# A change to a kernel

A Trainium2 kernel in raw Bass. Each change is traced through the code before it is run; then its result is given, and at the end why.

## The inputs

From the reference program:

~~~python
kernel_name = 'mk_rec_standalone_d1_rec_r8_2b2dd8'
_drawn_inputs = setup_inputs
def setup_inputs(seed: int=0):
    np.random.seed(seed)
    _w = jnp.asarray
    def _rec_inputs():
        import jax
        import jax.numpy as jnp
        _rk = jax.random.key(seed)
        r_features = jax.random.uniform(jax.random.fold_in(_rk, 1), (1024, 2, 5128), jnp.float32, 0.0, 1)
        r_stm = 0.00782532 + 1.00527 * jax.random.normal(jax.random.fold_in(_rk, 2), (1024, 2, 1), jnp.float32)
        return (r_features, r_stm)
    r_features, r_stm = _rec_inputs()
    def _L0_rec_setup():
        import jax, jax.numpy as jnp
        import numpy as np
        B, P, NUM_FEATURES, M = (512, 2, 5128, 512)
        key = jax.random.key(seed)
        ks = jax.random.split(key, 8)
        return {'features': jax.random.uniform(ks[0], (B, P, NUM_FEATURES), dtype=jnp.float32), 'stm': jax.random.normal(ks[1], (B, P, 1), dtype=jnp.float32), 'W_ft': jax.random.normal(ks[2], (M, NUM_FEATURES), dtype=jnp.float32) * 0.01, 'b_ft': jax.random.normal(ks[3], (M,), dtype=jnp.float32) * 0.01, 'W1': jax.random.normal(ks[4], (32, 2 * M), dtype=jnp.float32) * 0.05, 'b1': jax.random.normal(ks[5], (32,), dtype=jnp.float32) * 0.05, 'W2': jax.random.normal(ks[6], (1, 32), dtype=jnp.float32) * 0.1, 'b2': jax.random.normal(ks[7], (1,), dtype=jnp.float32) * 0.1}
    _L0_rec_all = _L0_rec_setup()
    _L0_rec_in = {k: v for k, v in _L0_rec_all.items() if k in ('W_ft', 'b_ft', 'W1', 'b1', 'W2', 'b2')}
    del _L0_rec_all
    return {'r_features': r_features, 'r_stm': r_stm, 'L0_rec_W_ft': _L0_rec_in['W_ft'], 'L0_rec_b_ft': _L0_rec_in['b_ft'], 'L0_rec_W1': _L0_rec_in['W1'], 'L0_rec_b1': _L0_rec_in['b1'], 'L0_rec_W2': _L0_rec_in['W2'], 'L0_rec_b2': _L0_rec_in['b2']}
def setup_inputs(seed=0):
    import zlib
    import numpy as np
    out = dict(_drawn_inputs(seed))
    spreads = {}
    factors = {'L0_rec_b_ft': 2.797}
    for name, (base, spread) in spreads.items():
        noise = np.random.default_rng([zlib.crc32(name.encode()), seed]).standard_normal(out[name].shape)
        drawn = base * np.exp(spread * noise) if base else spread * noise
        out[name] = jnp.asarray(drawn.astype(out[name].dtype))
    for name, factor in factors.items():
        out[name] = (out[name] * factor).astype(out[name].dtype)
    return out
~~~

## The kernel

This version passes the check below.

~~~python
from contextlib import ExitStack
import concourse.bass as bass
from concourse import mybir
F32 = mybir.dt.float32
F32R = mybir.dt.float32r
ALU = mybir.AluOpType
ACT = mybir.ActivationFunctionType
P = 128
BANK = 512
WARM_UP = 22
K_PAIRS = 20
COLS = 1024
MH = 256
PASSES = 3
STEPS = PASSES * K_PAIRS + K_PAIRS // 2
STAGED = 8
STAGED_HOME = 4
OPEN = 12
RAW = 6
RAW_HOME = 4
HI = 3
OPEN_HALVES = ((0, 0), (1, 0)) + tuple(
    half for g in range(2, STAGED) for half in ((g, 0), (g - 2, 1))) + (
    (STAGED - 2, 1), (STAGED - 1, 1)) + tuple(
    (g, pos) for g in range(STAGED, OPEN) for pos in range(2))
TURN = 2 * K_PAIRS
HALVES = (((0, 0, 0), (1, 1, 4)), ((1, 1, 0), (0, 0, 4)), ((1, 0, 0), (0, 1, 4)), ((0, 0, 0), (1, 1, 0)))
def pass_of(g):
    f = min(g // K_PAIRS, PASSES)
    return f, g - f * K_PAIRS
def feature_net(nc, x_p, w_p, x_rest, w_rest, stm, b_ft, w1_t, b1, w2_t, b2, out):
    L1 = w1_t.shape[2]
    Q = P // L1
    QB = BANK // Q
    M = 2 * MH
    UT = M // P
    PERSP = COLS // BANK
    KT1 = PERSP * UT
    R16 = x_rest.shape[0]
    ctx = ExitStack()
    with ctx:
        base = (nc.sbuf_base + 63) // 64 * 64
        place = [base]
        def sb(name, shape, dt=F32, at=None):
            nbytes = 4
            for n in shape[1:]:
                nbytes *= n
            offset = place[0] if at is None else at
            if at is None:
                place[0] += (nbytes + 63) // 64 * 64
            return nc.alloc_sbuf_tensor_at(name, shape, dt, offset=offset)
        def sem(name):
            return ctx.enter_context(nc.semaphore(name))
        CST = 2 * RAW_HOME
        TST = CST + 4
        KEPT = 2 * RAW
        OUT = TST + 8
        xs_at = place[0]
        xs = sb("xs", [P, TST + K_PAIRS, COLS])
        x_lo = [sb("x_lo_home", [P, CST, COLS], F32R, at=xs_at),
                sb("x_lo_early", [P, 4, COLS], F32R, at=xs_at + 4 * CST * COLS),
                sb("x_lo_late", [P, 4, COLS], F32R, at=xs_at + 4 * TST * COLS)]
        ws_at = place[0]
        ws = sb("ws", [P, KEPT + K_PAIRS, MH])
        w_lo = sb("w_lo", [P, RAW, 2, MH], F32R, at=ws_at)
        x_hi = sb("x_hi", [P, HI, 2, COLS], F32R)
        w_hi = sb("w_hi", [P, HI, 2, MH], F32R)
        c_at = place[0]
        c_early = sb("c_early", [P, 2, 2 * COLS])
        c_late = sb("c_late", [P, 2, 2 * COLS], at=xs_at + 4 * CST * COLS)
        c_all = [c_early[:, 0, :], c_early[:, 1, :], c_late[:, 0, :], c_late[:, 1, :]]
        open_early = sb("open_early", [P, STAGED_HOME, COLS], at=c_at)
        late_at = xs_at + 4 * (TST + K_PAIRS - STAGED + STAGED_HOME) * COLS
        open_late = sb("open_late", [P, STAGED - STAGED_HOME, COLS], at=late_at)
        xr_raw = sb("xr_raw", [P, COLS], at=c_at)
        wr_raw = sb("wr_raw", [P, 4, MH], at=c_at + 4 * COLS)
        xr_at = place[0]
        xr = sb("xr", [P, COLS], F32R)
        wr = sb("wr", [P, 4, MH], F32R)
        open_w = sb("open_w", [P, STAGED, MH], at=xr_at)
        stm_at = xs_at + 4 * (TST + 4) * COLS
        stm_all = sb("stm_all", [P, 2, COLS], at=stm_at)
        part = sb("part", [P, 2, BANK], at=stm_at + 8 * COLS)
        hid = sb("hid", [P, 2, QB], at=stm_at + 12 * COLS)
        res = sb("res", [Q, 2, QB], at=stm_at + 13 * COLS)
        b_ft_col = sb("b_ft_col", [P, UT])
        w1_sb = sb("w1_sb", [P, KT1, L1])
        b1_col = sb("b1_col", [P, 1])
        add_up = sb("add_up", [P, L1])
        w2_diag = sb("w2_diag", [P, Q])
        b2_col = sb("b2_col", [Q, 1])
        idle = sb("idle", [P, BANK // 2], mybir.dt.bfloat16)
        sums = ctx.enter_context(nc.psum_tensor("sums", [P, 8, BANK], F32))
        x_loaded = [sem(f"x_loaded{j}") for j in range(RAW)]
        w_loaded = [sem(f"w_loaded{j}") for j in range(RAW)]
        t_loaded = [sem(f"t_loaded{j}") for j in range(RAW)]
        s_loaded = [sem(f"s_loaded{j}") for j in range(RAW)]
        open_w_loaded = [sem(f"open_w_loaded{j}") for j in range(STAGED)]
        open_x_loaded = [sem(f"open_x_loaded{j}") for j in range(STAGED + 1)]
        open_hi = sem("open_hi")
        open_lo = sem("open_lo")
        a_done = sem("a_done")
        x_sum = sem("x_sum")
        w_sum = sem("w_sum")
        s_kept = sem("s_kept")
        x_hi_ready = sem("x_hi_ready")
        w_hi_ready = sem("w_hi_ready")
        x_lo_ready = sem("x_lo_ready")
        w_lo_ready = sem("w_lo_ready")
        step_done = sem("step_done")
        bank_full = sem("bank_full")
        drained = sem("drained")
        seeded = sem("seeded")
        idle_zeroed = sem("idle_zeroed")
        rest_zeroed = sem("rest_zeroed")
        rest_loaded = sem("rest_loaded")
        rest_hi = sem("rest_hi")
        rest_signed = sem("rest_signed")
        rest_ready = sem("rest_ready")
        const_zeroed = sem("const_zeroed")
        add_up_built = sem("add_up_built")
        b_loaded = sem("b_loaded")
        head_loaded = sem("head_loaded")
        stm_loaded = sem("stm_loaded")
        c_sum = sem("c_sum")
        act_ready = sem("act_ready")
        last_sum = sem("last_sum")
        l1_full = sem("l1_full")
        part_ready = sem("part_ready")
        l1_summed = sem("l1_summed")
        hid_ready = sem("hid_ready")
        l2_full = sem("l2_full")
        res_ready = sem("res_ready")
        stored = sem("stored")
        HEAD_DMAS = 2 + 2 * Q
        def slot(g):
            return g % RAW if g < TURN else (g - TURN) % RAW
        def raw_x(g):
            n = slot(g)
            if n < RAW_HOME:
                return 2 * n
            return (CST if g < TURN else TST) + 2 * (n - RAW_HOME)
        def raw_w(g):
            return 2 * slot(g)
        def open_x(g):
            return open_early[:, g, :] if g < STAGED_HOME else open_late[:, g - STAGED_HOME, :]
        def x_pair(g):
            f, k = pass_of(g)
            i = raw_x(g)
            j = TST + k if f < 2 else i + 1
            return xs[:, i:j + 1:j - i, :]
        def low_x(g):
            n = slot(g)
            if n < RAW_HOME:
                return x_lo[0][:, 2 * n:2 * n + 2, :]
            n = 2 * (n - RAW_HOME)
            return x_lo[1 if g < TURN else 2][:, n:n + 2, :]
        def w_pair(g):
            f, k = pass_of(g)
            i = raw_w(g)
            j = KEPT + k if f == 1 else i + 1
            return ws[:, i:j + 1:j - i, :]
        def loads_x(g):
            f, _ = pass_of(g)
            return 0 if g < STAGED else 2 if f == PASSES else 1
        def loads_w(g):
            f, _ = pass_of(g)
            return 2 if f == PASSES else 1
        def x_count(g):
            return 16 * sum(loads_x(i) for i in range(g + 1) if slot(i) == slot(g))
        def w_count(g):
            return 16 * sum(loads_w(i) for i in range(g + 1) if slot(i) == slot(g))
        def t_count(k):
            return 16 * (k // RAW + 1)
        def later(g):
            return g - OPEN + 1
        block = ctx.enter_context(nc.Block())
        @block.sync
        def _(sp):
            sp.dma_start(open_w[:, 0, :], w_p[0, :, 0, :]).then_inc(open_w_loaded[0], 16)
            sp.dma_start(open_x(0)[:, BANK:COLS], x_p[0, :, 0, BANK:COLS]).then_inc(open_x_loaded[STAGED], 16)
            for g, pos in OPEN_HALVES[1:2 * STAGED]:
                if pos == 0:
                    if g > 1:
                        sp.dma_start(open_w[:, g, :], w_p[g, :, 0, :]).then_inc(open_w_loaded[g], 16)
                    sp.dma_start(open_x(g), x_p[g, :, 0, :]).then_inc(open_x_loaded[g], 16)
                else:
                    if g >= RAW:
                        sp.wait_ge(step_done, g - RAW + 1)
                    n = slot(g)
                    sp.dma_start(ws[:, raw_w(g) + 1, :], w_p[g, :, 1, :]).then_inc(w_loaded[n], 16)
                    sp.dma_start(ws[:, KEPT + g, :], w_p[g, :, 2, :]).then_inc(s_loaded[n], 16)
                    sp.dma_start(xs[:, TST + g, :], x_p[g, :, 1, :]).then_inc(t_loaded[n], 16)
            for g in range(STAGED, STEPS):
                f, k = pass_of(g)
                if g in (TURN + RAW_HOME, TURN + RAW_HOME + 1):
                    sp.wait_ge(x_sum, TURN + 2 * (g - TURN - RAW_HOME + 1))
                elif TURN <= g < TURN + RAW_HOME:
                    sp.wait_ge(step_done, g - RAW_HOME + 1)
                elif g >= RAW:
                    sp.wait_ge(step_done, g - RAW + 1)
                i, j, n = raw_w(g), raw_x(g), slot(g)
                if f == 0:
                    sp.dma_start(ws[:, i:i + 2, :], w_p[k, :, 0:2, :]).then_inc(w_loaded[n], 16)
                    sp.dma_start(ws[:, KEPT + k, :], w_p[k, :, 2, :]).then_inc(s_loaded[n], 16)
                    sp.dma_start(xs[:, j, :], x_p[k, :, 0, :]).then_inc(x_loaded[n], 16)
                    sp.dma_start(xs[:, TST + k, :], x_p[k, :, 1, :]).then_inc(t_loaded[n], 16)
                elif f == 1:
                    sp.dma_start(ws[:, i:i + 2, :], w_p[k, :, 0:2, :]).then_inc(w_loaded[n], 16)
                    sp.dma_start(xs[:, j:j + 2, :], x_p[k, :, 1:3, :]).then_inc(x_loaded[n], 16)
                elif f == 2:
                    sp.dma_start(ws[:, i:i + 2, :], w_p[k, :, 2:4, :]).then_inc(w_loaded[n], 16)
                    sp.dma_start(xs[:, j:j + 2, :], x_p[k, :, 2:4, :]).then_inc(x_loaded[n], 16)
                else:
                    for pos in range(2):
                        sp.dma_start(ws[:, i + pos, :], w_p[2 * k + pos, :, 3, :]).then_inc(w_loaded[n], 16)
                        sp.dma_start(xs[:, j + pos, :], x_p[2 * k + pos, :, 3, :]).then_inc(x_loaded[n], 16)
                if g == TURN + 10:
                    sp.wait_ge(x_sum, TURN + 6)
                    sp.dma_start(stm_all[:, :, :].rearrange("p h n -> p (h n)"),
                                 stm.rearrange("(a n) -> a n", a=1).broadcast_to([P, 2 * COLS]))\
                        .then_inc(stm_loaded, 16)
            for n, h in enumerate((1, 0)):
                sp.wait_ge(res_ready, n + 1)
                sp.dma_start(out.rearrange("(h q n) -> h q n", h=2, q=Q)[h], res[:, h, :]).then_inc(stored, 16)
            sp.wait_ge(stored, 32)
        @block.gpsimd
        def _(pool):
            pool.memset(add_up[:, :], 0.0).then_inc(add_up_built, 1)
            pool.memset(b1_col[:, :], 0.0).then_inc(const_zeroed, 1)
            pool.memset(w2_diag[:, :], 0.0).then_inc(const_zeroed, 1)
            for g in range(P // L1):
                pool.wait_ge(add_up_built, g + 1)
                pool.affine_select(out=add_up[:, :], in_=add_up[:, :], compare_op=ALU.not_equal, fill=1.0,
                                   base=-L1 * g, pattern=[[-1, L1]], channel_multiplier=1)\
                    .then_inc(add_up_built, 1)
            pool.wait_ge(step_done, 9)
            pool.memset(xr_raw[:, :], 0.0).then_inc(rest_zeroed, 1)
            pool.memset(wr_raw[:, :, :], 0.0).then_inc(rest_zeroed, 1)
            pool.dma_start(b_ft_col[:, :], b_ft).then_inc(b_loaded, 16)
            pool.wait_ge(rest_zeroed, 2)
            for q in range(0, P, 32):
                pool.dma_start(xr_raw[q:q + R16, :], x_rest).then_inc(rest_loaded, 16)
                pool.dma_start(wr_raw[q:q + R16, :, :], w_rest).then_inc(rest_loaded, 16)
            pool.dma_start(w1_sb[:, :, :], w1_t).then_inc(head_loaded, 16)
            pool.wait_ge(const_zeroed, 2)
            pool.dma_start(b1_col[0:L1, :], b1).then_inc(head_loaded, 16)
            for q in range(Q):
                pool.dma_start(w2_diag[q * L1:(q + 1) * L1, q:q + 1], w2_t).then_inc(head_loaded, 16)
                pool.dma_start(b2_col[q:q + 1, :], b2).then_inc(head_loaded, 16)
        @block.scalar
        def _(sc):
            def open_half(n, g, pos):
                if g >= HI:
                    sc.wait_ge(step_done if pos else a_done, g - HI + 1)
                if pos == 0 and g < STAGED:
                    sc.wait_ge(open_w_loaded[g], 16)
                    nc.scalar.activation(w_hi[:, g % HI, 0, :], open_w[:, g, :], ACT.Copy).then_inc(open_hi, 1)
                    sc.wait_ge(open_x_loaded[g], 16)
                    if g == 0:
                        nc.scalar.activation(x_hi[:, 0, 0, 0:BANK], open_x(0)[:, 0:BANK], ACT.Copy)\
                            .then_inc(open_hi, 1)
                        sc.wait_ge(open_x_loaded[STAGED], 16)
                        nc.scalar.activation(x_hi[:, 0, 0, BANK:COLS], open_x(0)[:, BANK:COLS], ACT.Copy)\
                            .then_inc(open_hi, 1)
                    else:
                        nc.scalar.activation(x_hi[:, g % HI, 0, :], open_x(g), ACT.Copy).then_inc(open_hi, 1)
                elif pos == 0:
                    sc.wait_ge(w_loaded[slot(g)], w_count(g))
                    nc.scalar.activation(w_hi[:, g % HI, 0, :], ws[:, raw_w(g), :], ACT.Copy).then_inc(open_hi, 1)
                    sc.wait_ge(x_loaded[slot(g)], x_count(g))
                    nc.scalar.activation(x_hi[:, g % HI, 0, :], xs[:, raw_x(g), :], ACT.Copy).then_inc(open_hi, 1)
                else:
                    sc.wait_ge(w_sum, g + 1)
                    nc.scalar.activation(w_hi[:, g % HI, 1, :], ws[:, raw_w(g) + 1, :], ACT.Copy)\
                        .then_inc(open_hi, 1)
                    sc.wait_ge(x_sum, g + 1)
                    nc.scalar.activation(x_hi[:, g % HI, 1, :], xs[:, TST + g, :], ACT.Copy).then_inc(open_hi, 1)
            def round_step(g):
                f, k = pass_of(g)
                sc.wait_ge(step_done, g - HI + 1)
                if f < PASSES:
                    sc.wait_ge(w_sum, g + 1)
                else:
                    sc.wait_ge(w_loaded[slot(g)], w_count(g))
                nc.scalar.activation(w_hi[:, g % HI, :, :], w_pair(g), ACT.Copy).then_inc(w_hi_ready, 1)
                if f < PASSES:
                    sc.wait_ge(x_sum, g + 1)
                else:
                    sc.wait_ge(x_loaded[slot(g)], x_count(g))
                nc.scalar.activation(x_hi[:, g % HI, :, :], x_pair(g), ACT.Copy).then_inc(x_hi_ready, 1)
            def seed(b):
                sc.wait_ge(drained, 16 + b + 1)
                nc.scalar.activation(sums[:, b, :], c_all[0][:, b * BANK:(b + 1) * BANK], ACT.Identity,
                                     bias=b_ft_col[:, b // 2:b // 2 + 1]).then_inc(seeded, 1)
            def drain(f):
                for b in range(8):
                    if b < 7:
                        sc.wait_ge(bank_full, 7 * f + b + 1)
                    else:
                        sc.wait_ge(step_done, K_PAIRS * (f + 1))
                    half, n = divmod(b, 4)
                    src = sums[:, b, :]
                    cols = slice(n * BANK, (n + 1) * BANK)
                    if f == 0:
                        nc.scalar.activation(c_all[half][:, cols], src, ACT.Copy).then_inc(drained, 1)
                    elif f == 1:
                        bias = b_ft_col[:, 2 + n // 2:3 + n // 2]
                        if half == 0:
                            nc.scalar.activation(c_all[2][:, cols], src, ACT.Copy).then_inc(drained, 1)
                        else:
                            nc.scalar.activation(c_all[3][:, cols], src, ACT.Identity, bias=bias)\
                                .then_inc(drained, 1)
                    else:
                        m = 2 * half + n // 2
                        to = xs[:, OUT + 2 * half + n // 2, (n % 2) * BANK:(n % 2 + 1) * BANK]
                        nc.scalar.activation(to, src, ACT.Identity, bias=b_ft_col[:, m:m + 1])\
                            .then_inc(drained, 1)
                        if 1 <= b <= 4:
                            seed(b - 1)
            sc.dma_start(open_x(0)[:, 0:BANK], x_p[0, :, 0, 0:BANK]).then_inc(open_x_loaded[0], 16)
            sc.dma_start(open_w[:, 1, :], w_p[1, :, 0, :]).then_inc(open_w_loaded[1], 16)
            for n, (g, pos) in enumerate(OPEN_HALVES):
                open_half(n, g, pos)
            for g in range(OPEN, STEPS):
                if g == 15:
                    sc.wait_ge(rest_loaded, 16 * 8)
                    nc.scalar.activation(xr[:, :], xr_raw[:, :], ACT.Copy).then_inc(rest_hi, 1)
                    sc.wait_ge(rest_signed, 1)
                    nc.scalar.activation(wr[:, :, :], wr_raw[:, :, :], ACT.Copy).then_inc(rest_hi, 1)
                if g == K_PAIRS + 2:
                    sc.wait_ge(rest_ready, 3)
                    drain(0)
                if g == TURN + 2:
                    sc.wait_ge(b_loaded, 16)
                    drain(1)
                if g == 3 * K_PAIRS + 2:
                    drain(2)
                round_step(g)
            sc.wait_ge(head_loaded, 16 * HEAD_DMAS)
            for n, h in enumerate((1, 0)):
                sc.wait_ge(l1_full, n + 1)
                nc.scalar.activation(part[:, h, :], sums[:, 4 + n, :], ACT.Identity,
                                     bias=b1_col[:, 0:1]).then_inc(part_ready, 1)
        @block.vector
        def _(dve):
            def open_low(n, g, pos):
                before = 1 + 2 * n if n else 0
                if pos == 0 and g < STAGED:
                    w_src, x_src = open_w[:, g, :], open_x(g)
                elif pos == 0:
                    w_src, x_src = ws[:, raw_w(g), :], xs[:, raw_x(g), :]
                else:
                    w_src, x_src = ws[:, raw_w(g) + 1, :], xs[:, TST + g, :]
                dve.wait_ge(open_hi, before + 1)
                nc.vector.tensor_tensor(w_lo[:, slot(g), pos, :], w_src, w_hi[:, g % HI, pos, :].bitcast(F32),
                                        ALU.subtract).then_inc(open_lo, 1)
                pieces = ((0, BANK), (BANK, COLS)) if n == 0 else ((0, COLS),)
                for i, (a, b) in enumerate(pieces):
                    dve.wait_ge(open_hi, before + 2 + i)
                    nc.vector.tensor_tensor(low_x(g)[:, pos, a:b], x_src[:, a:b],
                                            x_hi[:, g % HI, pos, a:b].bitcast(F32), ALU.subtract)\
                        .then_inc(open_lo, 1)
            def sums_of(g):
                f, k = pass_of(g)
                i, j, n = raw_w(g), raw_x(g), slot(g)
                staged = g < STAGED
                dve.wait_ge(w_loaded[n], w_count(g))
                if f == 0:
                    if staged:
                        dve.wait_ge(open_w_loaded[g], 16)
                    dve.wait_ge(s_loaded[n], t_count(k))
                    nc.vector.tensor_tensor(ws[:, i + 1, :], ws[:, i + 1, :], ws[:, KEPT + k, :], ALU.add)\
                        .then_inc(w_sum, 1)
                    dve.wait_ge(t_loaded[n], t_count(k))
                    if staged:
                        dve.wait_ge(open_x_loaded[g], 16)
                        if g == 0:
                            dve.wait_ge(open_x_loaded[STAGED], 16)
                    else:
                        dve.wait_ge(x_loaded[n], x_count(g))
                    b11 = open_x(g) if staged else xs[:, j, :]
                    nc.vector.tensor_tensor(xs[:, TST + k, :], xs[:, TST + k, :], b11, ALU.subtract)\
                        .then_inc(x_sum, 1)
                    dve.wait_ge(w_sum, g + 1)
                    a11 = open_w[:, g, :] if staged else ws[:, i, :]
                    nc.vector.tensor_tensor(ws[:, KEPT + k, :], ws[:, i + 1, :], a11, ALU.subtract)\
                        .then_inc(s_kept, 1)
                elif f == 1:
                    nc.vector.tensor_tensor(ws[:, i, :], ws[:, i, :], ws[:, i + 1, :], ALU.subtract)\
                        .then_inc(w_sum, 1)
                    dve.wait_ge(x_loaded[n], x_count(g))
                    nc.vector.tensor_tensor(x_pair(g), xs[:, j + 1:j + 2, :].broadcast_to([P, 2, COLS]),
                                            x_pair(g), ALU.subtract).then_inc(x_sum, 1)
                elif f == 2:
                    dve.wait_ge(s_kept, K_PAIRS)
                    nc.vector.tensor_tensor(ws[:, i + 1, :], ws[:, i + 1, :], ws[:, KEPT + k, :], ALU.subtract)\
                        .then_inc(w_sum, 1)
                    dve.wait_ge(x_loaded[n], x_count(g))
                    nc.vector.tensor_tensor(xs[:, j + 1, :], xs[:, j + 1, :], xs[:, TST + k, :], ALU.subtract)\
                        .then_inc(x_sum, 1)
            def low_step(g):
                dve.wait_ge(s_kept, min(g + 1, K_PAIRS))
                dve.wait_ge(w_hi_ready, later(g))
                nc.vector.tensor_tensor(w_lo[:, slot(g), :, :], w_pair(g),
                                        w_hi[:, g % HI, :, :].bitcast(F32), ALU.subtract).then_inc(w_lo_ready, 1)
                dve.wait_ge(x_hi_ready, later(g))
                nc.vector.tensor_tensor(low_x(g), x_pair(g),
                                        x_hi[:, g % HI, :, :].bitcast(F32), ALU.subtract).then_inc(x_lo_ready, 1)
            def combine(block_, m, other, after):
                cols = slice(m * COLS, (m + 1) * COLS)
                dve.wait_ge(drained, after)
                nc.vector.tensor_tensor(c_all[block_][:, cols], c_all[block_][:, cols], other, ALU.add)\
                    .then_inc(c_sum, 1)
            def scale(block_, h, m, summed):
                cols = slice(m * COLS, (m + 1) * COLS)
                dve.wait_ge(stm_loaded, 16)
                dve.wait_ge(c_sum, summed)
                nc.vector.tensor_tensor(c_all[block_][:, cols], c_all[block_][:, cols],
                                        stm_all[:, h, :], ALU.mult).then_inc(c_sum, 1)
            def clip(block_, summed):
                dve.wait_ge(c_sum, summed)
                nc.vector.tensor_scalar(c_all[block_][:, :], c_all[block_][:, :], 0.0, 1.0, ALU.max, ALU.min)\
                    .then_inc(act_ready, 1)
            def hidden(n, h):
                dve.wait_ge(l1_summed, n + 1)
                nc.vector.tensor_scalar(hid[:, h, :], sums[:, 6 + n, 0:QB], 0.0, 1.0,
                                        ALU.max, ALU.min).then_inc(hid_ready, 1)
            def result(n, h):
                dve.wait_ge(head_loaded, 16 * HEAD_DMAS)
                dve.wait_ge(l2_full, n + 1)
                nc.vector.tensor_scalar(res[:, h, :], sums[0:Q, 4 + n, 0:QB],
                                        b2_col[:, 0:1], None, ALU.add).then_inc(res_ready, 1)
            nc.vector.memset(idle[:, :], 0.0).then_inc(idle_zeroed, 1)
            for n, (g, pos) in enumerate(OPEN_HALVES):
                if pos if g < STAGED else not pos:
                    sums_of(g)
                open_low(n, g, pos)
            sums_of(OPEN)
            fourth = PASSES * K_PAIRS
            for g in range(OPEN, STEPS):
                if g + 1 < STEPS:
                    sums_of(g + 1)
                if g == 13:
                    dve.wait_ge(rest_loaded, 16 * 8)
                    nc.vector.tensor_tensor(wr_raw[:, 2, :], wr_raw[:, 2, :], wr_raw[:, 0, :], ALU.subtract)\
                        .then_inc(rest_signed, 1)
                low_step(g)
                if g in (15, 16):
                    q = 32 if g == 15 else 96
                    dve.wait_ge(rest_hi, 1)
                    nc.vector.tensor_tensor(xr[q:q + 32, :], xr_raw[q:q + 32, :],
                                            xr[q:q + 32, :].bitcast(F32), ALU.subtract).then_inc(rest_ready, 1)
                if g == 17:
                    dve.wait_ge(rest_hi, 2)
                    nc.vector.tensor_tensor(wr[64:P, :, :], wr_raw[64:P, :, :], wr[64:P, :, :].bitcast(F32),
                                            ALU.subtract).then_inc(rest_ready, 1)
                for m in range(2):
                    cols = slice(m * COLS, (m + 1) * COLS)
                    if g == TURN + 5 + m:
                        combine(3, m, c_all[2][:, cols], 16)
                    if g == TURN + 8 + m:
                        dve.wait_ge(c_sum, m + 1)
                        combine(3, m, c_all[1][:, cols], 16)
                    if g == TURN + 14 + m:
                        scale(3, 1, m, m + 3)
                if g == TURN + 17:
                    clip(3, 6)
                if g == fourth + 2:
                    for m in range(2):
                        combine(1, m, xs[:, OUT + m, :], 24)
                if g == fourth + 3:
                    for m in range(2):
                        scale(1, 1, m, m + 7)
                    clip(1, 10)
                if g == fourth + 4:
                    for m in range(2):
                        combine(2, m, xs[:, OUT + 2 + m, :], 24)
                if g == fourth + 5:
                    for m in range(2):
                        scale(2, 0, m, m + 11)
                    clip(2, 14)
            for b in range(4):
                cols = slice(b * BANK, (b + 1) * BANK)
                dve.wait_ge(bank_full, 7 * PASSES + b + 1)
                nc.vector.scalar_tensor_tensor(out=c_all[0][:, cols], in0=sums[:, b, :], scalar=1.0,
                                               in1=stm_all[:, 0, (b % 2) * BANK:(b % 2 + 1) * BANK],
                                               op0=ALU.mult, op1=ALU.mult).then_inc(last_sum, 1)
                dve.wait_ge(last_sum, b + 1)
                nc.vector.tensor_scalar(c_all[0][:, cols], c_all[0][:, cols], 0.0, 1.0, ALU.max, ALU.min)\
                    .then_inc(act_ready, 1)
                if b == 1:
                    hidden(0, 1)
            result(0, 1)
            hidden(1, 0)
            result(1, 0)
        @block.tensor
        def _(pe):
            def product(bank, w, x, m, c, start, stop=False):
                return nc.tensor.matmul(sums[:, bank, :], w[:, m * P:(m + 1) * P], x[:, c * BANK:(c + 1) * BANK],
                                        start=start, stop=stop, skip_group_check=True)
            def operands(g, wpos, xpos):
                return (w_hi[:, g % HI, wpos, :], w_lo[:, slot(g), wpos, :],
                        x_hi[:, g % HI, xpos, :], low_x(g)[:, xpos, :])
            def open_products(n, g, pos):
                before = 1 + 2 * n if n else 0
                _, _, bank = HALVES[0][pos]
                wh, wl, xh, xl = operands(g, pos, pos)
                if n == 0:
                    for c in range(PERSP):
                        pe.wait_ge(open_hi, 2 + c)
                        for m in range(2):
                            product(m * 2 + c, wh, xh, m, c, True)
                    pe.wait_ge(open_lo, 1)
                    for m in range(2):
                        for c in range(PERSP):
                            product(m * 2 + c, wl, xh, m, c, False)
                    for c in range(PERSP):
                        pe.wait_ge(open_lo, 2 + c)
                        for m in range(2):
                            mm = product(m * 2 + c, wh, xl, m, c, False)
                    mm.then_inc(a_done, 1)
                    return
                pe.wait_ge(open_hi, before + 2)
                for m in range(2):
                    for c in range(PERSP):
                        product(bank + m * 2 + c, wh, xh, m, c, g == 0)
                pe.wait_ge(open_lo, before + 1)
                for m in range(2):
                    for c in range(PERSP):
                        product(bank + m * 2 + c, wl, xh, m, c, False)
                pe.wait_ge(open_lo, before + 2)
                for m in range(2):
                    for c in range(PERSP):
                        mm = product(bank + m * 2 + c, wh, xl, m, c, False)
                mm.then_inc(step_done if pos else a_done, 1)
            def step(g):
                f, k = pass_of(g)
                last = g == STEPS - 1 or (f < PASSES and k == K_PAIRS - 1)
                for n, (wpos, xpos, bank) in enumerate(HALVES[f]):
                    wh, wl, xh, xl = operands(g, wpos, xpos)
                    first = k == 0 and (n == 0 or f < PASSES)
                    start = first and (f == 0 or (f == 1 and bank == 4))
                    if n == 0:
                        pe.wait_ge(w_hi_ready, later(g))
                        pe.wait_ge(x_hi_ready, later(g))
                        if last:
                            pe.wait_ge(w_lo_ready, later(g))
                            pe.wait_ge(x_lo_ready, later(g))
                    for m in range(2):
                        for c in range(PERSP):
                            b = bank + m * 2 + c
                            if first:
                                if f < PASSES:
                                    pe.wait_ge(drained, 8 * (f - 1) + b + 1)
                                else:
                                    pe.wait_ge(seeded, b + 1)
                            product(b, wh, xh, m, c, start)
                            if last and f < PASSES:
                                product(b, wh, xl, m, c, False)
                                if (f, bank) in REST:
                                    nc.tensor.matmul(
                                        sums[:, b, :], wr[:, REST[f, bank], m * P:(m + 1) * P],
                                        xr[:, c * BANK:(c + 1) * BANK], start=False, stop=False,
                                        skip_group_check=True)
                                mm = product(b, wl, xh, m, c, False, stop=True)
                                if not (n == 1 and m == 1 and c == PERSP - 1):
                                    mm.then_inc(bank_full, 1)
                        if last and f < PASSES:
                            continue
                        if n == 0 and m == 0 and not last:
                            pe.wait_ge(w_lo_ready, later(g))
                            pe.wait_ge(x_lo_ready, later(g))
                        for c in range(PERSP):
                            product(bank + m * 2 + c, wh, xl, m, c, False)
                        for c in range(PERSP):
                            mm = product(bank + m * 2 + c, wl, xh, m, c, False)
                mm.then_inc(step_done, 1)
            def closing():
                g = STEPS - 1
                pe.wait_ge(w_lo_ready, later(g))
                pe.wait_ge(x_lo_ready, later(g))
                for m in range(2):
                    for c in range(PERSP):
                        b = m * 2 + c
                        for pos in range(2):
                            wh, wl, xh, xl = operands(g, pos, pos)
                            product(b, wh, xh, m, c, False)
                            product(b, wh, xl, m, c, False)
                            product(b, wl, xh, m, c, False)
                        nc.tensor.matmul(sums[:, b, :], wr[:, 3, m * P:(m + 1) * P],
                                         xr[:, c * BANK:(c + 1) * BANK], start=False, stop=True,
                                         skip_group_check=True).then_inc(bank_full, 1)
                        if b == 0:
                            add_halves(0, 1, True)
                        if b == 1:
                            add_halves(1, 0, False)
                        if b == 2:
                            first_layer_of_bank(0)
                first_layer_of_bank(1)
                second_layer(0, 1)
                first_layer_of_bank(2)
                first_layer_of_bank(3).then_inc(l1_summed, 1)
                second_layer(1, 0)
            REST = {(1, 4): 0, (2, 0): 1, (2, 4): 2}
            def first_layer(n, h, block_, mg, start, stop):
                for m in range(2):
                    for c in range(PERSP):
                        q = (c * 2 + m) * L1
                        mm = nc.tensor.matmul(sums[q:q + L1, 4 + n, :], w1_sb[:, c * UT + 2 * mg + m, :],
                                              c_all[block_][:, (m * 2 + c) * BANK:(m * 2 + c + 1) * BANK],
                                              start=start, stop=stop)
                return mm
            def first_layer_of_bank(b):
                m, c = divmod(b, PERSP)
                pe.wait_ge(act_ready, 3 + b + 1)
                for q in range(Q):
                    mm = nc.tensor.matmul(sums[q * L1:(q + 1) * L1, 7, 0:QB], w1_sb[:, c * UT + m, :],
                                          c_all[0][:, b * BANK + q * QB:b * BANK + (q + 1) * QB],
                                          start=False, stop=b == 3, skip_group_check=True)
                return mm
            def add_halves(n, h, whole):
                pe.wait_ge(part_ready, n + 1)
                for q in range(Q):
                    mm = nc.tensor.matmul(sums[q * L1:(q + 1) * L1, 6 + n, 0:QB], add_up[:, :],
                                          part[:, h, q * QB:(q + 1) * QB], start=True, stop=whole,
                                          skip_group_check=True)
                if whole:
                    mm.then_inc(l1_summed, 1)
            def second_layer(n, h):
                pe.wait_ge(hid_ready, n + 1)
                nc.tensor.matmul(sums[0:Q, 4 + n, 0:QB], w2_diag[:, :], hid[:, h, :],
                                 start=True, stop=True).then_inc(l2_full, 1)
            pe.wait_ge(idle_zeroed, 1)
            for _ in range(WARM_UP):
                nc.tensor.matmul(sums[:, 7, 0:BANK // 2], idle[:, 0:P], idle[:, :], start=True, stop=True)
            for n, (g, pos) in enumerate(OPEN_HALVES):
                open_products(n, g, pos)
            for g in range(OPEN, STEPS - 1):
                step(g)
                if g == K_PAIRS:
                    pe.wait_ge(rest_ready, 3)
            pe.wait_ge(head_loaded, 16 * HEAD_DMAS)
            pe.wait_ge(add_up_built, 1 + Q)
            pe.wait_ge(drained, 24)
            pe.wait_ge(act_ready, 2)
            first_layer(0, 1, 1, 0, True, False)
            first_layer(0, 1, 3, 1, False, True).then_inc(l1_full, 1)
            pe.wait_ge(act_ready, 3)
            first_layer(1, 0, 2, 1, True, True).then_inc(l1_full, 1)
            closing()
def kernel(**inputs):
    import numpy as np
    import concourse.bacc as bacc
    from concourse.bass_utils import run_bass_kernel_spmd
    arr = {k: np.asarray(v) for k, v in inputs.items()}
    x = arr["r_features"]
    w = arr["L0_rec_W_ft"]
    B, PERSP, F = x.shape
    half = B // 2
    full = 2 * K_PAIRS * P
    x_t = x.reshape(2, half, PERSP, F).transpose(3, 0, 2, 1).reshape(F, 2, PERSP * half)
    x_k = x_t[:full].reshape(K_PAIRS, 2, P, 2, COLS)
    x_p = np.stack([x_k[:, 0, :, 0], x_k[:, 0, :, 1], x_k[:, 1, :, 1], x_k[:, 1, :, 0]], axis=2)
    w_k = w.T[:full].reshape(K_PAIRS, 2, P, 2, MH)
    w_p = np.stack([w_k[:, 0, :, 0], w_k[:, 0, :, 1], w_k[:, 1, :, 1], w_k[:, 1, :, 0]], axis=2)
    rest = F - full
    x_rest = np.ascontiguousarray(x_t[full:].transpose(1, 0, 2)).reshape(2 * rest, COLS)
    w_last = w.T[full:]
    w_rest = np.zeros((2 * rest, 4, MH), w.dtype)
    w_rest[rest:, 0] = w_last[:, MH:]
    w_rest[rest:, 1] = w_last[:, :MH]
    w_rest[:rest, 2] = w_last[:, MH:]
    w_rest[:rest, 3] = w_last[:, :MH]
    laid_out = {
        "x_p": np.ascontiguousarray(x_p),
        "w_p": np.ascontiguousarray(w_p),
        "x_rest": x_rest,
        "w_rest": w_rest,
        "stm": np.ascontiguousarray(
            arr["r_stm"].reshape(2, half, PERSP).transpose(0, 2, 1)).reshape(-1),
        "b_ft": np.ascontiguousarray(arr["L0_rec_b_ft"].reshape(-1, 128).T),
        "w1_t": np.ascontiguousarray(arr["L0_rec_W1"].T.reshape(-1, 128, 32).transpose(1, 0, 2)),
        "b1": arr["L0_rec_b1"].reshape(-1, 1),
        "w2_t": np.ascontiguousarray(arr["L0_rec_W2"].T),
        "b2": arr["L0_rec_b2"].reshape(1, 1),
    }
    nc = bacc.Bacc("TRN2", target_bir_lowering=False, num_devices=1, dynamic_dma_scratch_size=4096)
    args = [nc.dram_tensor(k, a.shape, mybir.dt.from_np(a.dtype), kind="ExternalInput").ap()
            for k, a in laid_out.items()]
    out = nc.dram_tensor("out", (B,), F32, kind="ExternalOutput").ap()
    feature_net(nc, *args, out)
    r = run_bass_kernel_spmd(nc, [laid_out], core_ids=[0])
    return r.results[0]["out"].reshape(B, 1)
~~~

## The check

Each version is built for the chip and then run in the instruction-level simulator with its race detector on. The run must end, and the outputs must be finite and agree with the reference within bounds. A version can fail by a data race, a semaphore race, a deadlock, NaN or inf, wrong values, a read of memory that it has not written, or a refusal by the build. The simulator fills memory that was never written with NaN and refuses most reads of bytes that still belong to an earlier tile.

## Change 1, to the kernel above

~~~diff
--- before.py
+++ after.py
@@ -181,16 +181,9 @@
             sp.dma_start(open_x(0)[:, BANK:COLS], x_p[0, :, 0, BANK:COLS]).then_inc(open_x_loaded[STAGED], 16)
             for g, pos in OPEN_HALVES[1:2 * STAGED]:
                 if pos == 0:
-                    if g > 1:
-                        sp.dma_start(open_w[:, g, :], w_p[g, :, 0, :]).then_inc(open_w_loaded[g], 16)
                     sp.dma_start(open_x(g), x_p[g, :, 0, :]).then_inc(open_x_loaded[g], 16)
                 else:
-                    if g >= RAW:
-                        sp.wait_ge(step_done, g - RAW + 1)
-                    n = slot(g)
-                    sp.dma_start(ws[:, raw_w(g) + 1, :], w_p[g, :, 1, :]).then_inc(w_loaded[n], 16)
-                    sp.dma_start(ws[:, KEPT + g, :], w_p[g, :, 2, :]).then_inc(s_loaded[n], 16)
-                    sp.dma_start(xs[:, TST + g, :], x_p[g, :, 1, :]).then_inc(t_loaded[n], 16)
+                    sp.dma_start(xs[:, TST + g, :], x_p[g, :, 1, :]).then_inc(t_loaded[slot(g)], 16)
             for g in range(STAGED, STEPS):
                 f, k = pass_of(g)
                 if g in (TURN + RAW_HOME, TURN + RAW_HOME + 1):
@@ -226,6 +219,15 @@
             sp.wait_ge(stored, 32)
         @block.gpsimd
         def _(pool):
+            for g, pos in OPEN_HALVES[2:2 * STAGED]:
+                if pos == 0:
+                    pool.dma_start(open_w[:, g, :], w_p[g, :, 0, :]).then_inc(open_w_loaded[g], 16)
+                else:
+                    if g >= RAW:
+                        pool.wait_ge(step_done, g - RAW + 1)
+                    n = slot(g)
+                    pool.dma_start(ws[:, raw_w(g) + 1, :], w_p[g, :, 1, :]).then_inc(w_loaded[n], 16)
+                    pool.dma_start(ws[:, KEPT + g, :], w_p[g, :, 2, :]).then_inc(s_loaded[n], 16)
             pool.memset(add_up[:, :], 0.0).then_inc(add_up_built, 1)
             pool.memset(b1_col[:, :], 0.0).then_inc(const_zeroed, 1)
             pool.memset(w2_diag[:, :], 0.0).then_inc(const_zeroed, 1)
~~~

### Trace

**Step 1. The diff, hunk by hunk.**
- Hunk 1, `pos == 0` branch (sync): the loads of `open_w[:, g, :]` for g > 1, which increment `open_w_loaded[g]`, leave the queue. `open_x(g)` stays.
- Hunk 1, `pos == 1` branch (sync): the loads of `ws[:, raw_w(g) + 1, :]` (`w_loaded[n]`) and `ws[:, KEPT + g, :]` (`s_loaded[n]`) leave, and so does `sp.wait_ge(step_done, g - RAW + 1)` for g >= 6. The load of `xs[:, TST + g, :]` with `t_loaded[slot(g)]` stays.
- Hunk 2 (gpsimd): a loop over `OPEN_HALVES[2:16]` issues the `open_w` loads for g = 2..7 and the two `ws` loads for g = 0..7. The `step_done` wait covers g = 6 and 7. All of it stands ahead of the `add_up` memset.

**Step 2. The order of halves.** `OPEN_HALVES` begins (0,0), (1,0), (2,0), (0,1), (3,0), (1,1), (4,0), (2,1), (5,0), (3,1), (6,0), (4,1), (7,0), (5,1), (6,1), (7,1). That is sixteen entries. Sync walks entries 1 to 15, gpsimd entries 2 to 15. The skipped (1,0) has its weights loaded by scalar: `sc.dma_start(open_w[:, 1, :], ...)`. `open_w[:, 0, :]` is still loaded by sync. Every `open_w` row 0..7 therefore has one writer and one increment of 16.

**Step 3. Do the moved weight loads overwrite anything?** For g = 0..5 the rows `ws[2g+1]` and `ws[12+g]` are fresh. For g = 6, slot is 0 and the destination is `ws[1]`, which `w_lo[:, 0, 1, :]` also covers. Gpsimd first runs `pool.wait_ge(step_done, 1)`. That increment is on the last matmul of (0,1), after PE used `w_lo` of g = 0, and that low part follows DVE's sums of g = 0. For g = 7 the wait is for 2 and the row is `ws[3]`. The moved wait closes both for the weights.

**Step 4. Are `w_loaded` and `s_loaded` counts unambiguous across two queues?** `w_loaded[0]` takes 16 for g = 0 and 16 for g = 6. The second is issued after `step_done >= 1`, hence after DVE's `dve.wait_ge(w_loaded[n], w_count(g))` for g = 0. `s_loaded[0]` behaves alike. Sync's g = 8 raises `w_loaded[2]` after `step_done >= 3`, which implies that gpsimd's load for g = 2 was awaited and consumed. For g = 12, `step_done >= 7` covers gpsimd's g = 6. These counts stay separate.

**Step 5. Can gpsimd block somebody?** Its first wait is `step_done >= 1` at (6,1). Reaching it needs only the loads for (0,1), issued much earlier on the same queue. `step_done >= 2` needs g = 1, likewise already issued. The later `pool.wait_ge(step_done, 9)` is unchanged, and nothing before step 9 needs the memsets. No cycle. The DMAs are plain float32 copies between DRAM and SBUF, legal from gpsimd.

**Step 6. What did the removed sync wait also protect?** The remaining load in that branch is:

`sp.dma_start(xs[:, TST + g, :], x_p[g, :, 1, :]).then_inc(t_loaded[slot(g)], 16)`

First the bytes: `TST` is 12, so g = 6 writes `xs` row 18 and g = 7 writes row 19. `x_lo_early` covers rows 8..11. `open_late` begins at row 12 + 20 - 8 + 4 = 28. Nothing earlier occupies rows 18 and 19, so the destination is free without a wait.

**Step 7. And the semaphore?** `slot(6)` is 0 and `slot(7)` is 1. `t_loaded` has only `RAW` = 6 entries, so `t_loaded[0]` receives 16 from g = 0 and 16 from g = 6, while `t_loaded[1]` receives 16 from g = 1 and 16 from g = 7.

The consumer is `dve.wait_ge(t_loaded[n], t_count(k))`. For k = 0 the threshold is 16 * (0 // 6 + 1) = 16; for k = 6 it is 32. DVE at g = 0 waits for 16 and then reads `xs[:, TST + 0, :]` in the subtract that makes `x_sum`.

Before the change, sync could not issue g = 6 until `step_done >= 1`, which came after that DVE wait. After it, sync's instructions from its first line up to (7,1) contain no wait at all. The next one is `step_done >= 3` at g = 8, behind both loads.

**Step 8. Is there another order between the two increments?** Both DMAs go out on the sync queue. The Trainium skill's DMA page says that completion is not FIFO per issuing engine: each of up to 16 SDMA engines posts its own +1 as its share lands. Two DMAs in flight on one semaphore can fill each other's count, so a wait for 16 may pass before the first has fully landed; the page advises one semaphore per in-flight slot. A 128-partition tile uses all 16 engines, so a mixture such as 15 from g = 0 and 1 from g = 6 is a possible way to reach 16. Queue position does not close it.

No other wait helps. DVE's preceding waits for g = 0 are on `w_loaded[0]` and `s_loaded[0]`, which now concern gpsimd loads and say nothing about the `xs` load. The later `open_x_loaded[0]` and `open_x_loaded[STAGED]` concern other rows. The finding stands: the wait for 16 on `t_loaded[0]` can be met by increments of g = 6, and the same holds for `t_loaded[1]` with g = 1 and g = 7.

**Step 9. Remaining places.** Do g = 8 and onwards repeat it? g = 8 raises `t_loaded[2]` after `step_done >= 3`, and its predecessor g = 2 was consumed by then. g = 12 raises `t_loaded[0]` after `step_done >= 7`, past g = 6. These are sound. `open_x_loaded` has its own semaphore per g, with no sharing. The fault is confined to g = 6 and 7.

**Step 10. Weighing.** The unordered increments on `t_loaded[0]` exist on every schedule, since no wait separates the issues. A consequent early read of `xs[:, TST, :]` could happen on a chip on some timings, and the semaphore ambiguity is its cause. Deadlock, build refusal and plain wrong values have no support. The forecast is a semaphore race on `t_loaded[0]`, first met around DVE's wait at g = 0.

Verdict before the run: it fails with a semaphore race (chance of passing: 6 in 100).

### Result

The version failed with a semaphore race.

~~~text
SemaphoreRace: DVE (I-903) waits for semaphore $112 t_loaded0 >= 16, which can be met by SP (I-84) (incremented it to 16) and also by SP (I-95) (incremented it to 32): on hardware the wait may pass after either.
~~~

## Trying a fix

Steps 7 and 8 found this fault. DVE's wait for `t_loaded0 >= 16` is the one for g = 0; SP (I-84) is that load and SP (I-95) is g = 6, whose increment makes 32. The removed `sp.wait_ge(step_done, g - RAW + 1)` must return on sync, also for `t_loaded[1]`.

~~~diff
--- before.py
+++ after.py
@@ -184,4 +184,6 @@
                     sp.dma_start(open_x(g), x_p[g, :, 0, :]).then_inc(open_x_loaded[g], 16)
                 else:
+                    if g >= RAW:
+                        sp.wait_ge(step_done, g - RAW + 1)
                     sp.dma_start(xs[:, TST + g, :], x_p[g, :, 1, :]).then_inc(t_loaded[slot(g)], 16)
             for g in range(STAGED, STEPS):
~~~

The loads of g = 6 and 7 are then issued after `step_done` 1 and 2, hence after DVE's waits for g = 0 and 1, so 16 has one source. No cycle arises: both steps need only loads already issued. Counts and space stay unchanged. The remaining risk is a second fault among the weight loads on gpsimd, which the first may have hidden; their own waits appear sufficient. Chance of passing: 92 in 100.

The patched version stopped with an error in the simulator.

~~~text
RuntimeError: Attempt to update semaphore #108 w_loaded2 but it's being used by a software dma
~~~

### A second try, on top of the first

The message no longer names `t_loaded0`; another fault, which the first likely hid, shows. `w_loaded2` belongs to software DMAs since change 1: gpsimd's load of `ws[:, raw_w(g) + 1, :]` for g = 2 increments it. Sync updates it for g = 8, whose slot is also 2; this is likely the refused update. Waits order the two increments, as step 4 holds, but the kinds of DMA still mix. All six `w_loaded` and all six `s_loaded` have the same slip: gpsimd raises each for g = 0 to 7, sync from g = 8. A repair can give gpsimd's loads their own semaphores and take them out of the old counts. One per g suffices: DVE needs both `ws` rows before its first sum, so it waits for the total, 32.

~~~diff
--- before.py
+++ after.py
@@ -96,4 +96,5 @@
         t_loaded = [sem(f"t_loaded{j}") for j in range(RAW)]
         s_loaded = [sem(f"s_loaded{j}") for j in range(RAW)]
+        early_ws_loaded = [sem(f"early_ws_loaded{j}") for j in range(STAGED)]
         open_w_loaded = [sem(f"open_w_loaded{j}") for j in range(STAGED)]
         open_x_loaded = [sem(f"open_x_loaded{j}") for j in range(STAGED + 1)]
@@ -166,5 +167,5 @@
         def loads_w(g):
             f, _ = pass_of(g)
-            return 2 if f == PASSES else 1
+            return 0 if g < STAGED else 2 if f == PASSES else 1
         def x_count(g):
             return 16 * sum(loads_x(i) for i in range(g + 1) if slot(i) == slot(g))
@@ -173,4 +174,6 @@
         def t_count(k):
             return 16 * (k // RAW + 1)
+        def s_count(k):
+            return 16 * sum(1 for i in range(STAGED, k + 1) if slot(i) == slot(k))
         def later(g):
             return g - OPEN + 1
@@ -228,7 +231,6 @@
                     if g >= RAW:
                         pool.wait_ge(step_done, g - RAW + 1)
-                    n = slot(g)
-                    pool.dma_start(ws[:, raw_w(g) + 1, :], w_p[g, :, 1, :]).then_inc(w_loaded[n], 16)
-                    pool.dma_start(ws[:, KEPT + g, :], w_p[g, :, 2, :]).then_inc(s_loaded[n], 16)
+                    pool.dma_start(ws[:, raw_w(g) + 1, :], w_p[g, :, 1, :]).then_inc(early_ws_loaded[g], 16)
+                    pool.dma_start(ws[:, KEPT + g, :], w_p[g, :, 2, :]).then_inc(early_ws_loaded[g], 16)
             pool.memset(add_up[:, :], 0.0).then_inc(add_up_built, 1)
             pool.memset(b1_col[:, :], 0.0).then_inc(const_zeroed, 1)
@@ -370,9 +372,12 @@
                 i, j, n = raw_w(g), raw_x(g), slot(g)
                 staged = g < STAGED
-                dve.wait_ge(w_loaded[n], w_count(g))
+                if not staged:
+                    dve.wait_ge(w_loaded[n], w_count(g))
                 if f == 0:
                     if staged:
+                        dve.wait_ge(early_ws_loaded[g], 32)
                         dve.wait_ge(open_w_loaded[g], 16)
-                    dve.wait_ge(s_loaded[n], t_count(k))
+                    else:
+                        dve.wait_ge(s_loaded[n], s_count(k))
                     nc.vector.tensor_tensor(ws[:, i + 1, :], ws[:, i + 1, :], ws[:, KEPT + k, :], ALU.add)\
                         .then_inc(w_sum, 1)
~~~

Each semaphore is now raised by DMAs of one engine. For g = 8 the thresholds on `w_loaded[2]` and `s_loaded[2]` become 16; g = 12 likewise waits for 16 on slot 0, and later counts drop with the increments. The `t_loaded` counts are unchanged. Eight more semaphores should fit among 256. A miscounted threshold would deadlock, but the recount agrees; a further simulator rule on gpsimd's DMAs is the remaining risk. Chance of passing: 88 in 100.

The patched version passed the check.

The last run confirms both patches together in the simulator, not on a chip, and it does not test the hunks of the second one separately. They cure both faults and keep the weight loads on gpsimd; the early issue of the g = 6 and 7 `xs` loads is given up. "must return on sync" is too strong: separate `t_loaded` semaphores for those loads would also do. "A miscounted threshold would deadlock" holds for one too high; one too low releases DVE early.

## Why change 1 failed

The deciding rule comes from the first message, and the Trainium skill's DMA page supports it: DMAs in flight together can fill one count, and queue order does not prevent that. Before the change, sync's wait for `step_done >= 1` ahead of g = 6, and for 2 ahead of g = 7, protected the `xs` loads.

The second fault has a rule of its own, which the simulator's message gives: a semaphore that a software DMA uses is not to be updated from elsewhere. A DMA issued from gpsimd is a software DMA, one from sync a hardware DMA. Waits between their increments do not lift this. Before the change, sync alone raised these semaphores.

By that page a chip can be harmed by the first fault: DVE could read partly landed `xs[:, TST, :]` (not run). For the second fault the runs show only the simulator's refusal; the waits kept the counts apart, so no wrong value on a chip is shown.

The trace in hindsight. The forecast was right for the first failure. Step 7 decided it, and step 8 gave the mixed count that queue order does not exclude.

Step 4 is right that the counts stay apart, but asks nothing about the kind of DMA behind each increment. That hid the second fault: gpsimd and sync shared `w_loaded` and `s_loaded`. Step 5 calls the copies legal from gpsimd, which says nothing of the semaphores they raise.

Step 5 is false in saying "Reaching it needs only the loads for (0,1)". PE first runs (0,0), (1,0) and (2,0), so `step_done >= 1` also needs their loads, from sync, scalar and gpsimd. All are issued ahead of any wait on `step_done`, so its finding of no cycle stands.

Step 8 is incomplete where it lists DVE's preceding waits for g = 0 as those on `w_loaded[0]` and `s_loaded[0]`. `sums_of(0)` also waits for `open_w_loaded[0]`, and the earlier calls of `open_low` wait on `open_hi`. None of these waits covers the load of `xs[:, TST, :]`, so its finding stands.

The overlap on `t_loaded[1]` between g = 1 and g = 7, which the code shows, is not named in a message; the patched version does not have it.

To carry over. When loads move to another queue together with their wait, check every DMA left behind: if its semaphore is reused cyclically, something must still order the second use after the wait on the first, or after the increments that this wait counts, even when both DMAs share a queue. Where the new queue is gpsimd's, check also that no other engine raises the semaphores that the moved loads raise.
